# A change to a kernel

A Trainium2 kernel in raw Bass. Each change is traced through the code before it is run; then its result is given, and at the end why.

## The inputs

From the reference program:

~~~python
kernel_name = 'mk_prb_d1_jaxref_r8_b21353'
_drawn_inputs = setup_inputs
def setup_inputs(seed: int=0):
    np.random.seed(seed)
    _w = jnp.asarray
    def _L0_attn_setup():
        import jax, jax.numpy as jnp
        import numpy as np
        import math
        N_EMBED = 256
        N_HEAD = 16
        HEAD_DIM = N_EMBED // N_HEAD // 2
        LAYER = 2
        LAMBDA_INIT = 0.8 - 0.6 * math.exp(-0.3 * (LAYER - 1))
        B, T = (2, 256)
        EPS = 1e-05
        def _causal_sdpa(q, k, v):
            Tq = q.shape[2]
            scale = 1.0 / math.sqrt(q.shape[-1])
            scores = jnp.einsum('bhqd,bhkd->bhqk', q, k) * scale
            mask = jnp.tril(jnp.ones((Tq, Tq), dtype=bool))
            scores = jnp.where(mask, scores, -jnp.inf)
            probs = jax.nn.softmax(scores, axis=-1)
            return jnp.einsum('bhqk,bhkv->bhqv', probs, v)
        key = jax.random.key(seed)
        ks = jax.random.split(key, 7)
        s = 1.0 / math.sqrt(N_EMBED)
        return {'x': jax.random.normal(ks[0], (B, T, N_EMBED), dtype=jnp.float32), 'Wqkv': jax.random.normal(ks[1], (N_EMBED, 3 * N_EMBED), dtype=jnp.float32) * s, 'Wproj': jax.random.normal(ks[2], (N_EMBED, N_EMBED), dtype=jnp.float32) * s, 'lambda_q1': jax.random.normal(ks[3], (HEAD_DIM,), dtype=jnp.float32) * 0.1, 'lambda_k1': jax.random.normal(ks[4], (HEAD_DIM,), dtype=jnp.float32) * 0.1, 'lambda_q2': jax.random.normal(ks[5], (HEAD_DIM,), dtype=jnp.float32) * 0.1, 'lambda_k2': jax.random.normal(ks[6], (HEAD_DIM,), dtype=jnp.float32) * 0.1}
    _L0_attn_in = _L0_attn_setup()
    def _L0_ffn_setup():
        import jax, jax.numpy as jnp
        import numpy as np
        BF16 = jnp.bfloat16
        E4M3 = jnp.float8_e4m3fn
        FEATURES = 256
        HIDDEN = 1024
        B, S = (4, 256)
        def _qdot(x, w, out_dtype=BF16):
            return jnp.dot(x.astype(E4M3), w.astype(E4M3), preferred_element_type=out_dtype)
        key = jax.random.key(seed)
        k1, k2, k3 = jax.random.split(key, 3)
        x = jax.random.normal(k1, (B, S, FEATURES), dtype=BF16)
        w_gating = jax.random.normal(k2, (2, FEATURES, HIDDEN), dtype=jnp.float32) / np.sqrt(FEATURES)
        w_linear = jax.random.normal(k3, (HIDDEN, FEATURES), dtype=jnp.float32) / np.sqrt(HIDDEN)
        return {'x': x, 'w_gating': w_gating, 'w_linear': w_linear}
    _L0_ffn_in = _L0_ffn_setup()
    _d = {'L0_attn_x': _L0_attn_in['x'], 'L0_attn_Wqkv': _L0_attn_in['Wqkv'], 'L0_attn_Wproj': _L0_attn_in['Wproj'], 'L0_attn_lambda_q1': _L0_attn_in['lambda_q1'], 'L0_attn_lambda_k1': _L0_attn_in['lambda_k1'], 'L0_attn_lambda_q2': _L0_attn_in['lambda_q2'], 'L0_attn_lambda_k2': _L0_attn_in['lambda_k2'], 'L0_ffn_w_gating': _L0_ffn_in['w_gating'], 'L0_ffn_w_linear': _L0_ffn_in['w_linear']}
    _x0 = _d['L0_attn_x']
    _d['L0_attn_x'] = jax.random.normal(jax.random.fold_in(jax.random.key(seed), 1), (1, 1024, 256), dtype=_x0.dtype)
    del _x0
    return _d
def setup_inputs(seed=0):
    import zlib
    import numpy as np
    out = dict(_drawn_inputs(seed))
    spreads = {}
    factors = {'L0_attn_lambda_k1': 41.885, 'L0_attn_lambda_q2': 6.881, 'L0_attn_lambda_k2': 4.014}
    for name, (base, spread) in spreads.items():
        noise = np.random.default_rng([zlib.crc32(name.encode()), seed]).standard_normal(out[name].shape)
        drawn = base * np.exp(spread * noise) if base else spread * noise
        out[name] = jnp.asarray(drawn.astype(out[name].dtype))
    for name, factor in factors.items():
        out[name] = (out[name] * factor).astype(out[name].dtype)
    return out
~~~

## The kernel

This version passes the check below. Parts that the changes do not touch are left out, as marked.

~~~python
import math
from contextlib import ExitStack
import concourse.bass as bass
from concourse import mybir
ALU = mybir.AluOpType
ACT = mybir.ActivationFunctionType
AX_X = mybir.AxisListType.X
F32 = mybir.dt.float32
BF16 = mybir.dt.bfloat16
FP8 = mybir.dt.float8e4
I32 = mybir.dt.int32
P = 128
T = 1024
C = 256
TB = T // P
KC = C // P
HEADS = 16
DK = 8
DV = 16
HG = 4
J = 4
BR = 2
HID = 1024
HC = HID // P
HALF = 512
NPART = 3
ROWS = NPART * NPART * DK
ROWS_M = ROWS + NPART
VW = 32
UNIT = 3 * HALF
# ... lines 31 to 33 left out
SCALE = 1.0 / math.sqrt(DK)
NEG = -3.0e38
MARGIN = 1.02
SAFE = 40.0
PIECES = [
    [(0, 4, 0, 0), (3, 1, 384, 512), (1, 3, 128, 640), (0, 4, 512, 1024)],
    [(1, 4, 512, 0), (2, 4, 512, 512), (3, 4, 512, 1024)],
# ... lines 41 to 67 stand in the diff
    def __init__(self, eng, sem):
        self.eng, self.sem, self.base, self.n = eng, sem, 0, 0
    def mark(self, ins):
        ins.then_inc(self.sem, 1)
        self.n += 1
    def wait(self):
        self.eng.wait_ge(self.sem, self.base + self.n)
    def step(self, ins):
        self.mark(ins)
        self.wait()
# ... lines 78 to 83 left out
def diff_attention_ffn_kernel(nc, x, w_qkv, w_proj, lq1, lk1, lq2, lk2, w_gating, w_linear, out):
    x_rows = x[0].rearrange("(b p) c -> p b c", p=P)
    out_rows = out[0].rearrange("(b p) c -> p b c", p=P)
    with ExitStack() as ctx:
        def sb(name, shape, dt):
            return ctx.enter_context(nc.sbuf_tensor(name, shape, dt))
        def sem(name):
            return ctx.enter_context(nc.semaphore(name))
        ps = ctx.enter_context(nc.psum_tensor("ps", [P, 8, HALF], F32))
        probs = sb("probs", [P, STEPS, UNIT], F32)
        arena = probs[:, :, :].rearrange("p s u -> p (s u)")
        taken = [0]
        def early(words):
            at = taken[0]
# ... lines 98 to 100 left out
        w_gate = early(2 * KC * HID).rearrange("p (g k h) -> p g k h", g=2, k=KC)
        w_lin = early(HC * C).rearrange("p (c n) -> p c n", c=HC)
        parts = early(4 * NPART * T // 2).bitcast(BF16).rearrange("p (i a t) -> p i a t", i=4, a=NPART)
        max_rest = early(2 * T)[0:32, :].rearrange("p (a t) -> p a t", a=2)
        w_q = early(KC * 3 * C).rearrange("p (k n) -> p k n", k=KC)
        xn = early(TB * C).rearrange("p (b c) -> p b c", b=TB)
        hidden16 = arena[:, STEPS * UNIT - HC * T // 2:STEPS * UNIT].bitcast(BF16).rearrange(
            "p (c t) -> p c t", c=HC)
        hidden = sb("hidden", [P, HC, T], FP8)
        squares = sb("squares", [P, 4, T], BF16)
        x_sb = sb("x_sb", [P, TB, C], F32)
        xn_t = sb("xn_t", [P, KC, T], F32)
        x8 = sb("x8", [P, KC, T], FP8)
        w_gate8 = sb("w_gate8", [P, 2, KC, HID], FP8)
        w_lin8 = sb("w_lin8", [P, HC, C], FP8)
        w_p = sb("w_p", [P, 2, C], F32)
        lam_in = sb("lam_in", [P, 4, DK], F32)
        lam_w = sb("lam_w", [P, 16], F32)
        lam_junk = sb("lam_junk", [P, 2, DK], F32)
        neg_lam = sb("neg_lam", [P, 1], F32)
        stats = sb("stats", [P, TB, 6], F32)
        mean_var = sb("mean_var", [P, TB, 2], F32)
# ... lines 123 to 131 stand in the diff
        q_st = sb("q_st", [P, BR, J, T], BF16)
        k_st = sb("k_st", [P, BR, J, T], BF16)
        causal = sb("causal", [P, T], BF16)
        max_junk = sb("max_junk", [P, 2, T], BF16)
        picks = sb("picks", [P, BR, HG * BR * J], BF16)
        k_most = sb("k_most", [32, 4], F32)
        most = sb("most", [32, 2, 32], F32)
        flag = sb("flag", [1, 2], I32)
        max_now = sb("max_now", [P, BR, TB, J], F32)
        max_all = sb("max_all", [P, TB, HG * BR * J], F32)
        max_parts = sb("max_parts", [32, NPART, T], BF16)
# ... lines 143 to 145 left out
        diff_now = sb("diff_now", [P, 32, DV], F32)
        square = sb("square", [P, 32, DV], F32)
        ss_now = sb("ss_now", [P, 32], F32)
        newton = sb("newton", [P, 4, 32], F32)
        halved = sb("halved", [P, 32], I32)
# ... lines 151 to 160 stand in the diff
            "ident_set", "causal_set", "ones_set", "v_cleared", "v_ones"))
        dve_own, pool_own, act_own = sem("dve_own"), sem("pool_own"), sem("act_own")
        pool_went_on, dve_went_on = sem("pool_went_on"), sem("dve_went_on")
        dve_general = sem("dve_general")
        var_ready, root_ready, xn_ready, xt_ready, xt_out, x8_ready = (sem(n) for n in (
            "var_ready", "root_ready", "xn_ready", "xt_ready", "xt_out", "x8_ready"))
        qk_ready, hi_ready, rest_ready, mid_ready, low_ready = (sem(n) for n in (
            "qk_ready", "hi_ready", "rest_ready", "mid_ready", "low_ready"))
        v_ready, v_out = sem("v_ready"), sem("v_out")
        parts_written = [sem("parts_written0"), sem("parts_written1")]
        w8_ready, up_ready, gelu_ready, hidden_ready, down_ready, ffn_out, res_ready = (sem(n) for n in (
            "w8_ready", "up_ready", "gelu_ready", "hidden_ready", "down_ready", "ffn_out", "res_ready"))
        dots_ready, lam_exp, lam_ready = sem("dots_ready"), sem("lam_exp"), sem("lam_ready")
        st_in = [sem("stack0_in"), sem("stack1_in")]
        row_scores, row_taken, max_ready, max_t, m_written = (sem(n) for n in (
            "row_scores", "row_taken", "max_ready", "max_t", "m_written"))
        row_st_in = [sem("row_stack0_in"), sem("row_stack1_in")]
        again_in = [sem("again0_in"), sem("again1_in")]
        picks_set, squared, norms_ready, bound_ready, flag_ready, max_split, zeros_set = (sem(n) for n in (
            "picks_set", "squared", "norms_ready", "bound_ready", "flag_ready", "max_split", "zeros_set"))
        scores_ready, exp_done, masked = sem("scores_ready"), sem("exp_done"), sem("masked")
# ... lines 182 to 199 stand in the diff
            sp.dma_start(q_st[ROWS:ROWS_M, br, :, :],
                         m_dram[bass.ds(hg * (BR * J) + br * J, J)].rearrange("h a t -> a h t")
# ... lines 202 to 209 stand in the diff
                for k in range(KC):
                    sp.dma_start(w_gate[:, g, k, :], w_gating[g, k * P:(k + 1) * P, :]).then_inc(wg_in, 16)
            for n, v in enumerate((lq1, lk1, lq2, lk2)):
                sp.dma_start(lam_in[:, n, :], v.partition_broadcast(P)).then_inc(lam_in_s, 16)
            sp.dma_start(w_lin, w_linear.rearrange("(c p) n -> p c n", p=P)).then_inc(wl_in, 16)
            for j in range(J):
                for e in range(2):
# ... lines 217 to 233 stand in the diff
                for br in range(BR):
                    sp.wait_ge(st_in[br], 64)
                    sp.sem_inc(row_st_in[br], 64)
                with sp.Fori(1, HG) as i:
                    for br in range(BR):
                        sp.wait_ge(row_scores, i * (BR * J * TB) + (br - 1) * J * TB)
                        load_stack(sp, i, br, row_st_in, False)
                sp.wait_ge(row_scores, HG * BR * J * TB)
                for br in range(BR):
                    load_stack(sp, 0, br, again_in, False)
                for br in range(BR):
                    sp.wait_ge(again_in[br], 64)
                sp.wait_ge(max_split, 1)
            sp.dma_start(m_dram, max_parts[:, :, :]).then_inc(m_written, 16)
            sp.wait_ge(m_written, 16)
            for br in range(BR):
                load_m(sp, 0, br)
            with sp.Fori(1, HG) as i:
                for br in range(BR):
# ... lines 253 to 259 stand in the diff
        def _(pool):
            own = Own(pool, pool_own)
            own.step(pool.memset(ident[:, :], 0.0))
            pool.affine_select(out=ident[:, :], in_=ident[:, :], pattern=[[-1, P]], compare_op=ALU.not_equal,
                               fill=1.0, base=0, channel_multiplier=1).then_inc(ident_set, 1)
            pool.wait_ge(ident_set, 1)
            pool.memset(k_st[64:96, :, :, :], 1.0).then_inc(ones_set, 1)
            pool.wait_ge(ones_set, 1)
            own.step(pool.memset(v_all[:, :, :, :], 0.0))
            pool.memset(v_all[:, :, :, :].rearrange("p g b (j w) -> p (g b j) w", j=J)[:, :, DV:DV + 1], 1.0
                        ).then_inc(v_ones, 1)
            own.step(pool.memset(picks[:, :, :], 0.0))
            for br in range(BR):
                v = picks[:, br, :].rearrange("p (g s j) -> p g s j", g=HG, s=BR)[:, :, br, :]
                own.step(pool.memset(v, 1.0))
                own.step(pool.affine_select(out=v, in_=v, pattern=[[-J * DK, HG], [-DK, J]], compare_op=ALU.is_ge,
                                            fill=0.0, base=0, channel_multiplier=1))
                pool.affine_select(out=v, in_=v, pattern=[[J * DK, HG], [DK, J]], compare_op=ALU.is_ge,
                                   fill=0.0, base=DK - 1, channel_multiplier=-1).then_inc(picks_set, 1)
                pool.wait_ge(picks_set, br + 1)
            own.step(pool.memset(causal[:, :], 0.0))
# ... lines 281 to 288 stand in the diff
            with pool.Fori(0, HG * BR) as g:
                for n in range(STEPS):
                    if not DIAGONALS[n // J]:
                        continue
                    pool.wait_ge(exp_done, g * STEPS + n + 1)
                    pool.sem_inc(pool_went_on, 1)
                    for at, stride, count in DIAGONALS[n // J]:
                        blocks, pattern = probs[:, n, at:at + P], [[1, P]]
                        if count > 1:
                            blocks = probs[:, n, at:at + stride * count].rearrange(
                                "p (k s) -> p k s", k=count)[:, :, 0:P]
                            pattern = [[0, count], [1, P]]
                        ins = pool.affine_select(out=blocks, in_=blocks, pattern=pattern, compare_op=ALU.is_ge,
                                                 fill=0.0, base=0, channel_multiplier=-1)
                    ins.then_inc(masked, 1)
            for h in range(2):
                pool.wait_ge(ffn_out, h + 1)
                pool.tensor_tensor(x_sb[:, 4 * h:4 * h + 4, :].rearrange("p b c -> p (b c)"),
# ... lines 307 to 330 stand in the diff
                if u > 0:
                    mid(act, u - 1)
            mid(act, 7)
            act.wait_ge(v_ones, 1)
            for b in range(TB):
                act.wait_ge(v_ready, b // 2 + 1)
# ... lines 337 to 354 stand in the diff
            with act.Fori(0, HG * BR) as g:
                for n in range(STEPS):
                    act.wait_ge(scores_ready, g * STEPS + n + 1)
                    if n == 9:
                        act.wait_ge(hidden_cast, HC)
                    act.activation(probs[:, n, :], ps[:, 3 * (n % 2):3 * (n % 2) + 3, :].rearrange(
# ... lines 361 to 365 left out
            for h in range(2):
                act.wait_ge(down_ready, h + 1)
                act.activation(ffn[:, h, :], ps[:, 2 * h:2 * h + 2, :].rearrange("p b n -> p (b n)"), ACT.Copy
                               ).then_inc(ffn_out, 1)
        def bound(dve, own):
            dve.wait_ge(norms_ready, 1)
            q2 = ps[0:32, 0:2, :].rearrange("p b n -> p (b n)")
            own.step(dve.tensor_reduce(k_most[:, 0:1], ps[0:32, 2:4, :].rearrange("p b n -> p (b n)"), AX_X, ALU.max))
            dve.wait_ge(zeros_set, 1)
            dve.tensor_scalar(max_parts[:, 0, :], q2, k_most[:, 0:1], -0.5 * MARGIN, ALU.add, ALU.mult
                              ).then_inc(bound_ready, 1)
            dve.wait_ge(bound_ready, 1)
            own.step(dve.tensor_reduce(most[:, 0, 0:1], max_parts[:, 0, :], AX_X, ALU.min))
            own.step(dve.transpose(most[:, 1, :], most[:, 0, :]))
            own.step(dve.tensor_reduce(k_most[0:1, 2:3], most[0:1, 1, :], AX_X, ALU.min))
            own.step(dve.tensor_scalar(k_most[0:1, 3:4], k_most[0:1, 2:3], -SAFE / SCALE, -1.0,
                                       ALU.is_ge, ALU.mult))
            dve.tensor_scalar(flag[0:1, 0:1], k_most[0:1, 3:4], 1.0, None, ALU.add).then_inc(flag_ready, 1)
        @block.vector
        def _(dve):
# ... lines 386 to 392 stand in the diff
                    own.mark(dve.bn_aggr(mean_var[:, b, :], stats[:, b, :]))
                own.wait()
                dve.tensor_scalar(rstd[:, 0, 4 * h:4 * h + 4], mean_var[:, 4 * h:4 * h + 4, 1], EPS, None, ALU.add
                                  ).then_inc(var_ready, 1)
            stats_of(0)
            for h in range(2):
                dve.wait_ge(root_ready, h + 1)
                own.step(dve.reciprocal(rstd[:, 2, 4 * h:4 * h + 4], rstd[:, 1, 4 * h:4 * h + 4]))
                for b in range(4 * h, 4 * h + 4):
                    dve.tensor_scalar(xn[:, b, :], x_sb[:, b, :], mean_var[:, b, 0:1], rstd[:, 2, b:b + 1],
                                      ALU.subtract, ALU.mult).then_inc(xn_ready, 1)
# ... lines 404 to 424 stand in the diff
                dve.tensor_tensor(rest[:, u % 2, :], ps[:, (4 + u) % 8, :],
                                  parts[:, i, 0, h * HALF:(h + 1) * HALF], ALU.subtract).then_inc(rest_ready, 1)
# ... lines 427 to 454 stand in the diff
            dve.wait_ge(hidden_ready, len(FFN))
            for c in range(HC):
                dve.tensor_copy(hidden[:, c, :], hidden16[:, c, :], saturate=False).then_inc(hidden_cast, 1)
            dve.wait_ge(flag_ready, 1)
            with dve.If(dve.value_load(flag[0:1, 0:1], min_val=0, max_val=1) == 1):
# ... lines 460 to 462 left out
                with dve.Fori(0, HG) as i:
                    for br in range(BR):
                        for j in range(J):
                            for b in range(TB):
                                w = (br * J + j) * TB + b
                                keys = P * (b + 1)
                                dve.wait_ge(row_scores, i * (BR * J * TB) + w + 1)
                                dve.wait_ge(row_taken, i * (BR * J * TB) + w + 1)
                                dve.sem_inc(dve_went_on, 1)
                                dve.tensor_tensor_reduce(
                                    out=max_junk[:, w % 2, 0:keys],
                                    in0=ps[:, 2 * (w % 2):2 * (w % 2) + 2, :].rearrange("p b n -> p (b n)")[:, 0:keys],
                                    in1=causal[:, T - keys:T], scale=1.0, scalar=NEG, op0=ALU.add, op1=ALU.max,
                                    accum_out=max_now[:, br, b, j:j + 1]).then_inc(row_taken, 1)
                        dve.wait_ge(row_taken, i * (BR * J * TB) + (br + 1) * J * TB + 2)
# ... lines 478 to 487 left out
            dve.wait_ge(v_out, TB)
            for h in range(2):
                dve.tensor_copy(v_now[:, 4 * h:4 * h + 4, :], v_all[:, 0, 4 * h:4 * h + 4, :]).then_inc(v_set[h], 1)
            for h in range(2):
                dve.sem_inc(o_taken[h], 1)
            def take(i, br, h, last):
                dve.wait_ge(o_ready[h], i * BR + br + 1)
                dve.transpose(o_t[:, br, 16 * h:16 * h + 16, :].rearrange("p b w -> p (b w)"), ps[:, 6 + h, :]
                              ).then_inc(o_taken[h], 1)
                if br == 1 and not last:
                    dve.tensor_copy(v_now[:, 4 * h:4 * h + 4, :],
                                    v_all[:, bass.ds(i + 1, 1), 4 * h:4 * h + 4, :]).then_inc(v_set[h], 1)
            def divide(i, br, h, b):
                dve.wait_ge(o_taken[h], i * BR + br + 2)
# ... lines 502 to 518 left out
            def finish(i):
                for br in range(BR):
                    take(i, br, 0, False)
                    take(i, br, 1, False)
                    dve.wait_ge(o_taken[0], i * BR + br + 2)
# ... lines 524 to 527 left out
                for _ in range(3):
                    own.step(dve.scalar_tensor_tensor(ms_sum, root, -0.5, root, ALU.mult, ALU.mult))
                    own.step(dve.tensor_tensor(u, ms_sum, ms, ALU.mult))
                    own.step(dve.scalar_tensor_tensor(root, u, 1.5, root, ALU.add, ALU.mult))
                own.step(scale_by_root(i, both))
            def finish_last(i):
                halves = [slice(0, 16), slice(16, 32)]
# ... lines 535 to 540 left out
                for h in range(2):
                    dve.wait_ge(rms_ready, h + 1)
                    own.step(dve.reciprocal(root[:, halves[h]], u[:, halves[h]]))
                    own.step(scale_by_root(i, halves[h]))
                    dve.transpose(out_t[:, 1, h * HALF:(h + 1) * HALF],
                                  fin[:, halves[h], 2:4, :].rearrange("p b g d -> p b (g d)")).then_inc(out_t_ready, 1)
            with dve.Fori(0, HG - 1) as i:
                own.enter(i, 4 + 4 + 2 + 9 + 1)
                finish(i)
# ... lines 550 to 560 stand in the diff
            pe.wait_ge(ident_set, 1)
            def transposes(h):
                for b in range(4 * h, 4 * h + 4):
                    pe.wait_ge(xn_ready, b + 1)
                    for k in range(KC):
                        ins = pe.transpose(ps[:, 2 * h + k, (b % 4) * P:(b % 4 + 1) * P],
                                           xn[:, b, k * P:(k + 1) * P], ident[:, :])
                ins.then_inc(xt_ready, 1)
# ... lines 569 to 579 stand in the diff
            for b in range(TB):
                pe.wait_ge(rest_ready, b // 2 + 1)
                for k in range(KC):
                    ins = pe.matmul(ps[:, 4 + b // 2, (b % 2) * C:(b % 2 + 1) * C],
                                    xn_t[:, k, b * P:(b + 1) * P], w_q[:, k, 2 * C:3 * C],
# ... lines 585 to 620 stand in the diff
                        for j in range(J):
                            for b in range(TB):
                                w = (br * J + j) * TB + b
                                pe.wait_ge(row_taken, i * (BR * J * TB) + w + 1)
                                for h in range(b // 4 + 1):
                                    n = min(HALF, P * (b + 1) - h * HALF)
                                    ins = pe.matmul(ps[:, 2 * (w % 2) + h, 0:n], q_st[0:ROWS, br, j, b * P:(b + 1) * P],
                                                    k_st[0:ROWS, br, j, h * HALF:h * HALF + n], start=True, stop=True)
                                ins.then_inc(row_scores, 1)
                pe.wait_ge(max_ready, HG * BR)
                for b in range(TB):
                    ins = pe.transpose(ps[0:32, 4 + b // 4, (b % 4) * P:(b % 4 + 1) * P], max_all[:, b, :], ident[:, :])
                ins.then_inc(max_t, 1)
            def scores(i, n):
                br, u, j = n // STEPS, n % STEPS // J, n % J
# ... lines 636 to 643 stand in the diff
                    bank = 3 * (n % 2) + at // HALF
                    ins = pe.matmul(ps[:, bank, at % HALF:at % HALF + wide * P],
                                    k_st[0:ROWS_M, br, j, kb * P:(kb + 1) * P],
                                    q_st[0:ROWS_M, br, j, q0:q0 + wide * P], start=True, stop=True)
# ... lines 648 to 689 stand in the diff
                        scores(i, n + LAG)
                    else:
                        scores(i + 1, n + LAG - BR * STEPS)
                    values(i, n)
            all_units = HG * BR * STEPS
            for n in range(BR * STEPS):
                if n + LAG < BR * STEPS:
                    scores(HG - 1, n + LAG)
                if n == BR * STEPS - 4:
                    pe.wait_ge(exp_done, all_units - 1)
                    pe.wait_ge(w8_ready, 5)
                    pe.wait_ge(hidden_cast, HC)
                    for b in range(DOWN_EARLY):
                        down(b)
                values(HG - 1, n)
            pe.wait_ge(exp_done, all_units)
# ... lines 706 to 713 stand in the diff
    import numpy as np
    import concourse.bacc as bacc
    from concourse.bass_utils import run_bass_kernel_spmd
    nc = bacc.Bacc("TRN2", target_bir_lowering=False, num_devices=1)
    arrays, args = {}, []
    for name in _INS:
        a = np.ascontiguousarray(inputs[name])
        arrays[name] = a
        args.append(nc.dram_tensor(name, a.shape, mybir.dt.from_np(a.dtype), kind="ExternalInput").ap())
    out = nc.dram_tensor("out", (1, T, C), F32, kind="ExternalOutput").ap()
# ... lines 724 to 726 left out
~~~

## The check

Each version is built for the chip and then run in the instruction-level simulator with its race detector on. The run must end, and the outputs must be finite and agree with the reference within bounds. A version can fail by a data race, a semaphore race, a deadlock, NaN or inf, wrong values, a read of memory that it has not written, or a refusal by the build. The simulator fills memory that was never written with NaN and refuses most reads of bytes that still belong to an earlier tile.

## Change 1, to the kernel above

~~~diff
--- before.py
+++ after.py
@@ -41,27 +41,14 @@
     [(2, 2, 256, 0), (6, 2, 768, 256), (7, 1, 896, 512), (5, 3, 640, 640), (4, 4, 512, 1024)],
 ]
 DIAGONALS = [[(0, 512, 2), (640, 0, 1)], [], [(0, 256, 3), (640, 384, 2)]]
-VALUE_ORDER = [[0, 3, 2, 1], [0, 1, 2], [0, 4, 3, 2, 1]]
 STEPS = 12
-def value_steps():
-    steps = []
-    for u, order in enumerate(VALUE_ORDER):
-        blocks = [(u, PIECES[u][p][0], 1, PIECES[u][p][2] + P * w, PIECES[u][p][3] + P * w, u == 0 and p in (0, 3) and w == 0)
-                  for p in order for w in range(PIECES[u][p][1])]
-        for at in range(0, len(blocks), 3):
-            merged = []
-            for b in blocks[at:at + 3]:
-                if merged and merged[-1][1] == b[1] and merged[-1][4] + P * merged[-1][2] == b[4] \
-                        and merged[-1][3] // HALF == b[3] // HALF:
-                    merged[-1] = (*merged[-1][:2], merged[-1][2] + 1, *merged[-1][3:])
-                else:
-                    merged.append(b)
-            steps.append(merged)
-    return steps
-VALUE_STEPS = value_steps()
+VALUE_STEPS = [(0, 0), (0, 3), (0, 2), (0, 1), (1, 0), (1, 1), (1, 2), (2, 4), (2, 0), (2, 3), (2, 1), (2, 2)]
+OPENS = (0, 1)
 CLOSES = (8, 11)
+SECOND_KEYS = 7
+QK_UNITS = [(0, 0), (1, 0), (2, 0), (0, 1), (1, 1), (3, 0), (2, 1), (3, 1)]
 FFN = [(h, c) for h in range(2) for c in range(HC)]
-PAIR = [2, 3, 2, 3] + [0, 1, 2, 3] * 3
+PAIR = [2, 3, 0, 1, 2, 3, 0, 1, 2, 0, 1, 3, 0, 1, 2, 3]
 RING = 4
 DOWN_EARLY = 3
 class Own:
@@ -123,9 +110,8 @@
         rstd = sb("rstd", [P, 3, TB], F32)
         ident = sb("ident", [P, P], F32)
         rest = sb("rest", [P, 2, HALF], F32)
-        ring = w_gate.rearrange("p g k h -> p (g k h)").bitcast(BF16)[:, 0:3 * RING * HALF].rearrange(
-            "p (w r n) -> p w r n", w=3, r=RING)
-        gate16, gated, up16 = (ring[:, n] for n in range(3))
+        gated = w_gate.rearrange("p g k h -> p (g k h)").bitcast(BF16)[:, 0:RING * HALF].rearrange(
+            "p (r n) -> p r n", r=RING)
         ffn = rest[:, :, :].bitcast(BF16)
         v_all = sb("v_all", [P, HG, TB, J * VW], F32)
         v_now = sb("v_now", [P, TB, J * VW], F32)
@@ -151,10 +137,10 @@
         fin = xn_t[:, :, :].rearrange("p k t -> p (k t)").rearrange("p (b g d) -> p b g d", b=32, g=HG)
         out_t = squares[:, :, :].rearrange("p i t -> p (i t)").bitcast(F32).rearrange("p (h t) -> p h t", h=2)
         y = arena[:, 4 * T:6 * T].rearrange("p (b c) -> p b c", b=TB)
-        q_dram = nc.dram_tensor("q_parts", [BR, HEADS, NPART, DK, T], BF16, kind="Internal").ap()
-        k_dram = nc.dram_tensor("k_parts", [BR, HEADS, NPART, NPART, DK, T], BF16, kind="Internal").ap()
+        q_dram = nc.dram_tensor("q_parts", [BR, NPART, DK, HEADS, T], BF16, kind="Internal").ap()
+        k_dram = nc.dram_tensor("k_parts", [BR, NPART, DK, HEADS, T], BF16, kind="Internal").ap()
         m_dram = nc.dram_tensor("m_parts", [HG * BR * J, NPART, T], BF16, kind="Internal").ap()
-        x_in = [sem(f"x_in{b}") for b in range(TB)]
+        x_in = [sem(f"x_in{b}") for b in range(TB // 2)]
         wq_in, wg_in, wl_in, wp_in, lam_in_s = (sem(n) for n in (
             "wq_in", "wg_in", "wl_in", "wp_in", "lam_in_s"))
         ident_set, causal_set, ones_set, v_cleared, v_ones = (sem(n) for n in (
@@ -182,18 +168,19 @@
         o_ready = [sem("o_ready0"), sem("o_ready1")]
         o_taken = [sem("o_taken0"), sem("o_taken1")]
         v_set = [sem("v_set0"), sem("v_set1")]
-        gate_out, up_out, hidden_cast, norms_used = (sem(n) for n in ("gate_out", "up_out", "hidden_cast", "norms_used"))
+        hidden_cast = sem("hidden_cast")
         ms_ready, rms_ready, out_t_ready, y_ready, y_added, y_out = (sem(n) for n in (
             "ms_ready", "rms_ready", "out_t_ready", "y_ready", "y_added", "y_out"))
         block = ctx.enter_context(nc.Block())
-        TENSORS = [("q", 0), ("k", 0), ("q", 1), ("k", 1)]
         def load_stack(sp, hg, br, arrived, with_max):
             heads = bass.ds(hg * J, J)
+            q = q_dram[br, :, :, heads].rearrange("a d h t -> (a d) (h t)")
+            sp.dma_start(q_st[0:ROWS, br, :, :],
+                         q.unsqueeze(0).broadcast_to([NPART, NPART * DK, J * T])).then_inc(arrived[br], 16)
             for b in range(NPART):
-                sp.dma_start(q_st[24 * b:24 * b + 24, br, :, :],
-                             q_dram[br, heads].rearrange("h a d t -> (a d) h t")).then_inc(arrived[br], 16)
-            sp.dma_start(k_st[0:ROWS, br, :, :],
-                         k_dram[br, heads].rearrange("h b a d t -> (b a d) h t")).then_inc(arrived[br], 16)
+                k = k_dram[br, b, :, heads].rearrange("d h t -> d (h t)")
+                sp.dma_start(k_st[24 * b:24 * b + 24, br, :, :],
+                             k.unsqueeze(0).broadcast_to([NPART, DK, J * T])).then_inc(arrived[br], 16)
             if with_max:
                 load_m(sp, hg, br)
         def load_m(sp, hg, br):
@@ -202,8 +189,8 @@
                          ).then_inc(st_in[br], 16)
         @block.sync
         def _(sp):
-            for b in range(TB // 2):
-                sp.dma_start(x_sb[:, b, :], x_rows[:, b, :]).then_inc(x_in[b], 16)
+            for b in (0, 4):
+                sp.dma_start(x_sb[:, b:b + 2, :], x_rows[:, b:b + 2, :]).then_inc(x_in[b // 2], 16)
             for k in range(KC):
                 sp.dma_start(w_q[:, k, :], w_qkv[k * P:(k + 1) * P, :]).then_inc(wq_in, 16)
             for g in range(2):
@@ -217,17 +204,15 @@
                     sp.dma_start(w_p[32 * j + 16 * e:32 * j + 16 * e + 16, :, :],
                                  w_proj.rearrange("(p e j d) n -> e j d p n", p=2, e=2, j=J)[e, j]
                                  ).then_inc(wp_in, 16)
-            for i, (kind, br) in enumerate(TENSORS):
-                sp.wait_ge(low_ready, 4 + i + 1)
-                for a in range(NPART):
-                    if kind == "q":
-                        sp.dma_start(q_dram[br, :, a], parts[:, i, a, :]).then_inc(parts_written[br], 16)
-                    else:
-                        for r in range(NPART):
-                            sp.dma_start(k_dram[br, :, a, r], parts[:, i, a, :]).then_inc(parts_written[br], 16)
             sp.wait_ge(ones_set, 1)
             for br in range(BR):
-                sp.wait_ge(parts_written[br], 16 * (NPART + NPART * NPART))
+                for i in (2 * br, 2 * br + 1):
+                    sp.wait_ge(low_ready, QK_UNITS.index((i, 1)) + 1)
+                    to = (q_dram, k_dram)[i % 2]
+                    for a in range(NPART):
+                        sp.dma_start(to[br, a].rearrange("d h t -> h d t"), parts[:, i, a, :]
+                                     ).then_inc(parts_written[br], 16)
+                sp.wait_ge(parts_written[br], 16 * 2 * NPART)
                 load_stack(sp, 0, br, st_in, False)
             sp.wait_ge(flag_ready, 1)
             with sp.If(sp.value_load(flag[0:1, 0:1], min_val=0, max_val=1) == 1):
@@ -253,7 +238,7 @@
                     sp.wait_ge(scores_ready, i * (BR * STEPS) + (br - 1) * STEPS)
                     load_stack(sp, i, br, st_in, True)
             for b in range(TB // 2):
-                sp.wait_ge(y_added, b + 1)
+                sp.wait_ge(y_added, 2 * b + 2)
                 sp.dma_start(out_rows[:, 2 * b:2 * b + 2, :], y[:, 2 * b:2 * b + 2, :]).then_inc(y_out, 16)
             sp.wait_ge(y_out, 64)
         @block.gpsimd
@@ -281,8 +266,11 @@
             pool.affine_select(out=causal[:, T - P:T], in_=causal[:, T - P:T], pattern=[[-1, P]],
                                compare_op=ALU.is_ge, fill=NEG, base=0, channel_multiplier=1
                                ).then_inc(causal_set, 1)
+            own.step(pool.memset(most[:, :, :], 0.0))
+            pool.memset(max_parts[:, :, :], 0.0).then_inc(zeros_set, 1)
             for u in range(8):
-                i, cols = u % 4, slice(u // 4 * HALF, (u // 4 + 1) * HALF)
+                i, h = QK_UNITS[u]
+                cols = slice(h * HALF, (h + 1) * HALF)
                 pool.wait_ge(hi_ready, u + 1)
                 pool.tensor_tensor(squares[:, i, cols], parts[:, i, 0, cols], parts[:, i, 0, cols], ALU.mult
                                    ).then_inc(squared, 1)
@@ -307,24 +295,24 @@
                                    x_sb[:, 4 * h:4 * h + 4, :].rearrange("p b c -> p (b c)"),
                                    ffn[:, h, :], ALU.add).then_inc(res_ready, 1)
         def mid(act, u):
-            i, h = u % 4, u // 4
+            i, h = QK_UNITS[u]
             act.wait_ge(rest_ready, u + 1)
             act.activation(parts[:, i, 1, h * HALF:(h + 1) * HALF], rest[:, u % 2, :], ACT.Copy
                            ).then_inc(mid_ready, 1)
         @block.scalar
         def _(act):
             own = Own(act, act_own)
-            for b in range(TB // 2, TB):
-                act.dma_start(x_sb[:, b, :], x_rows[:, b, :]).then_inc(x_in[b], 16)
+            for b in (2, 6):
+                act.dma_start(x_sb[:, b:b + 2, :], x_rows[:, b:b + 2, :]).then_inc(x_in[b // 2], 16)
             for h in range(2):
                 act.wait_ge(var_ready, h + 1)
                 act.activation(rstd[:, 1, 4 * h:4 * h + 4], rstd[:, 0, 4 * h:4 * h + 4], ACT.Sqrt).then_inc(root_ready, 1)
-            for h in range(2):
                 act.wait_ge(xt_ready, h + 1)
-                act.activation(xn_t[:, :, h * HALF:(h + 1) * HALF], ps[:, 2 * h:2 * h + 2, :], ACT.Copy
-                               ).then_inc(xt_out, 1)
+                for k in range(KC):
+                    act.activation(xn_t[:, k, h * HALF:(h + 1) * HALF], ps[:, 2 * h + k, :], ACT.Copy
+                                   ).then_inc(xt_out, 1)
             for u in range(8):
-                i, h = u % 4, u // 4
+                i, h = QK_UNITS[u]
                 cols = slice(h * HALF, (h + 1) * HALF)
                 act.wait_ge(qk_ready, u + 1)
                 act.activation(parts[:, i, 0, cols], ps[:, (4 + u) % 8, :], ACT.Copy).then_inc(hi_ready, 1)
@@ -337,18 +325,12 @@
                 act.activation(v_all[:, :, b, :].rearrange("p g (j w) -> p g j w", j=J)[:, :, :, 0:DV],
                                ps[:, 4 + b // 2, (b % 2) * C:(b % 2 + 1) * C].rearrange(
                                    "p (g j d) -> p g j d", g=HG, j=J), ACT.Copy).then_inc(v_out, 1)
-            for s in range(len(FFN) + 1):
-                if s < len(FFN):
-                    act.wait_ge(up_ready, s + 1)
-                    if s >= RING:
-                        act.wait_ge(gelu_ready, s - RING + 1)
-                    act.activation(gate16[:, s % RING, :], ps[:, 2 * PAIR[s], :], ACT.Copy).then_inc(gate_out, 1)
-                if s > 0:
-                    act.wait_ge(gate_out, s)
-                    if s > RING:
-                        act.wait_ge(hidden_ready, s - RING)
-                    act.activation(gated[:, (s - 1) % RING, :], gate16[:, (s - 1) % RING, :], ACT.Gelu_apprx_tanh
-                                   ).then_inc(gelu_ready, 1)
+            for n in range(len(FFN)):
+                act.wait_ge(up_ready, n + 1)
+                if n >= RING:
+                    act.wait_ge(hidden_ready, n - RING + 1)
+                act.activation(gated[:, n % RING, :], ps[:, 2 * PAIR[n], :], ACT.Gelu_apprx_tanh
+                               ).then_inc(gelu_ready, 1)
             act.wait_ge(dots_ready, 2)
             act.activation(lam_w[:, 2:4], lam_w[:, 0:2], ACT.Exp).then_inc(lam_exp, 1)
             act.wait_ge(hidden_ready, len(FFN))
@@ -386,7 +368,7 @@
             own = Own(dve, dve_own)
             def stats_of(h):
                 for b in range(4 * h, 4 * h + 4):
-                    dve.wait_ge(x_in[b], 16)
+                    dve.wait_ge(x_in[b // 2], 16)
                     own.mark(dve.bn_stats(stats[:, b, :], x_sb[:, b, :]))
                 own.wait()
                 for b in range(4 * h, 4 * h + 4):
@@ -404,21 +386,17 @@
                 if h == 0:
                     stats_of(1)
             for h in range(2):
-                dve.wait_ge(xt_out, h + 1)
+                dve.wait_ge(xt_out, (h + 1) * KC)
                 dve.tensor_copy(x8[:, :, h * HALF:(h + 1) * HALF], xn_t[:, :, h * HALF:(h + 1) * HALF],
                                 saturate=False).then_inc(x8_ready, 1)
-            dve.wait_ge(wg_in, 64)
-            for g in range(2):
-                for k in range(KC):
-                    dve.tensor_copy(w_gate8[:, g, k, :], w_gate[:, g, k, :], saturate=False).then_inc(w8_ready, 1)
             def low(u):
-                i, h = u % 4, u // 4
+                i, h = QK_UNITS[u]
                 dve.wait_ge(mid_ready, u + 1)
                 cols = slice(h * HALF, (h + 1) * HALF)
                 dve.tensor_tensor(parts[:, i, 2, cols], rest[:, u % 2, :], parts[:, i, 1, cols], ALU.subtract
                                   ).then_inc(low_ready, 1)
             for u in range(8):
-                i, h = u % 4, u // 4
+                i, h = QK_UNITS[u]
                 if u >= 2:
                     dve.wait_ge(low_ready, u - 1)
                 dve.wait_ge(hi_ready, u + 1)
@@ -427,28 +405,22 @@
                 if u > 0:
                     low(u - 1)
             low(7)
-            dve.wait_ge(wl_in, 16)
-            dve.tensor_copy(w_lin8[:, :, :], w_lin, saturate=False).then_inc(w8_ready, 1)
+            dve.wait_ge(wg_in, 64)
+            for g in range(2):
+                for k in range(KC):
+                    dve.tensor_copy(w_gate8[:, g, k, :], w_gate[:, g, k, :], saturate=False).then_inc(w8_ready, 1)
             dve.wait_ge(lam_in_s, 64)
             for n in range(2):
                 dve.tensor_tensor_reduce(out=lam_junk[:, n, :], in0=lam_in[:, 2 * n, :], in1=lam_in[:, 2 * n + 1, :],
                                          scale=1.0, scalar=0.0, op0=ALU.mult, op1=ALU.add,
                                          accum_out=lam_w[:, n:n + 1]).then_inc(dots_ready, 1)
-            dve.memset(max_parts[:, :, :], 0.0).then_inc(zeros_set, 1)
-            own.step(dve.memset(most[:, :, :], 0.0))
             bound(dve, own)
-            for s in range(len(FFN) + 1):
-                if s < len(FFN):
-                    dve.wait_ge(up_ready, s + 1)
-                    if s >= RING:
-                        dve.wait_ge(hidden_ready, s - RING + 1)
-                    dve.tensor_copy(up16[:, s % RING, :], ps[:, 2 * PAIR[s] + 1, :]).then_inc(up_out, 1)
-                if s > 0:
-                    h, c = FFN[s - 1]
-                    dve.wait_ge(up_out, s)
-                    dve.wait_ge(gelu_ready, s)
-                    dve.tensor_tensor(hidden16[:, c, h * HALF:(h + 1) * HALF], up16[:, (s - 1) % RING, :],
-                                      gated[:, (s - 1) % RING, :], ALU.mult).then_inc(hidden_ready, 1)
+            dve.wait_ge(wl_in, 16)
+            dve.tensor_copy(w_lin8[:, :, :], w_lin, saturate=False).then_inc(w8_ready, 1)
+            for n, (h, c) in enumerate(FFN):
+                dve.wait_ge(gelu_ready, n + 1)
+                dve.tensor_tensor(hidden16[:, c, h * HALF:(h + 1) * HALF], ps[:, 2 * PAIR[n] + 1, :],
+                                  gated[:, n % RING, :], ALU.mult).then_inc(hidden_ready, 1)
             dve.wait_ge(lam_exp, 1)
             own.step(dve.tensor_tensor(lam_w[:, 4:5], lam_w[:, 3:4], lam_w[:, 2:3], ALU.subtract))
             own.step(dve.tensor_scalar(neg_lam[:, :], lam_w[:, 4:5], -LAMBDA_INIT, None, ALU.add))
@@ -550,11 +522,10 @@
                 own.leave(HG - 1)
             dve.transpose(out_t[:, 0, :], fin[:, :, 0:2, :].rearrange("p b g d -> p b (g d)")).then_inc(out_t_ready, 1)
             finish_last(HG - 1)
-            for b in range(TB // 2):
-                dve.wait_ge(res_ready, b // 2 + 1)
+            for b in range(TB):
+                dve.wait_ge(res_ready, b // 4 + 1)
                 dve.wait_ge(y_ready, b + 1)
-                dve.tensor_tensor(y[:, 2 * b:2 * b + 2, :].rearrange("p b c -> p (b c)"), ps[:, 4 + b, :],
-                                  x_sb[:, 2 * b:2 * b + 2, :].rearrange("p b c -> p (b c)"), ALU.add
+                dve.tensor_tensor(y[:, b, :], ps[:, 4 + b // 2, (b % 2) * C:(b % 2 + 1) * C], x_sb[:, b, :], ALU.add
                                   ).then_inc(y_added, 1)
         @block.tensor
         def _(pe):
@@ -569,11 +540,11 @@
             transposes(0)
             pe.wait_ge(wq_in, 32)
             for u in range(8):
-                i, h = u % 4, u // 4
+                i, h = QK_UNITS[u]
                 if u == 1:
                     transposes(1)
-                pe.wait_ge(xt_out, h + 1)
                 for k in range(KC):
+                    pe.wait_ge(xt_out, h * KC + k + 1)
                     ins = pe.matmul(ps[:, (4 + u) % 8, :], w_q[:, k, i * P:(i + 1) * P],
                                     xn_t[:, k, h * HALF:(h + 1) * HALF], start=(k == 0), stop=(k == KC - 1))
                 ins.then_inc(qk_ready, 1)
@@ -585,36 +556,34 @@
                                     start=(k == 0), stop=(k == KC - 1))
                 if b % 2 == 1:
                     ins.then_inc(v_ready, 1)
-            pe.wait_ge(rest_ready, 8)
-            pe.wait_ge(picks_set, BR)
-            pe.wait_ge(squared, 8)
-            for t in range(2):
-                for half in range(2):
-                    for br in range(BR):
-                        ins = pe.matmul(ps[0:32, 2 * t + half, :], picks[:, br, :],
-                                        squares[:, 2 * br + t, half * HALF:(half + 1) * HALF],
-                                        start=(br == 0), stop=(br == BR - 1))
-            ins.then_inc(norms_ready, 1)
+                if b == 5:
+                    pe.wait_ge(rest_ready, 8)
+                    pe.wait_ge(picks_set, BR)
+                    pe.wait_ge(squared, 8)
+                    for t in range(2):
+                        for half in range(2):
+                            for br in range(BR):
+                                ins = pe.matmul(ps[0:32, 2 * t + half, :], picks[:, br, :],
+                                                squares[:, 2 * br + t, half * HALF:(half + 1) * HALF],
+                                                start=(br == 0), stop=(br == BR - 1))
+                    ins.then_inc(norms_ready, 1)
             pe.wait_ge(x8_ready, 2)
             pe.wait_ge(w8_ready, 4)
-            for s, (h, c) in enumerate(FFN):
-                if s == 0:
-                    pe.wait_ge(v_out, TB)
-                if s == 4:
+            for n, (h, c) in enumerate(FFN):
+                if n < 2:
+                    pe.wait_ge(v_out, TB // 2 * (n + 1))
+                elif n < 4:
                     pe.wait_ge(bound_ready, 1)
-                if s in (2, 3) or s >= 6:
-                    before = s - 2 if s < 4 else s - 4
-                    pe.wait_ge(gate_out, before + 1)
-                    pe.wait_ge(up_out, before + 1)
+                else:
+                    pe.wait_ge(hidden_ready, max(m for m in range(n) if PAIR[m] == PAIR[n]) + 1)
                 for g in range(2):
                     for k in range(KC):
-                        ins = pe.matmul(ps[:, 2 * PAIR[s] + g, :], w_gate8[:, g, k, c * P:(c + 1) * P],
+                        ins = pe.matmul(ps[:, 2 * PAIR[n] + g, :], w_gate8[:, g, k, c * P:(c + 1) * P],
                                         x8[:, k, h * HALF:(h + 1) * HALF], start=(k == 0), stop=(k == KC - 1))
                 ins.then_inc(up_ready, 1)
             pe.wait_ge(flag_ready, 1)
             with pe.If(pe.value_load(flag[0:1, 0:1], min_val=0, max_val=1) == 1):
-                pe.wait_ge(gate_out, len(FFN))
-                pe.wait_ge(up_out, len(FFN))
+                pe.wait_ge(hidden_ready, len(FFN))
                 with pe.Fori(0, HG) as i:
                     for br in range(BR):
                         pe.wait_ge(row_st_in[br], i * 64 + 64)
@@ -636,8 +605,7 @@
                 if n % STEPS == 0:
                     pe.wait_ge(st_in[br], i * 80 + 80)
                 if isinstance(i, int) and i == 0 and n < 2:
-                    pe.wait_ge(gate_out, len(FFN) - 2 + n)
-                    pe.wait_ge(up_out, len(FFN) - 2 + n)
+                    pe.wait_ge(hidden_ready, len(FFN) - 2 + n)
                 else:
                     pe.wait_ge(exp_done, i * (BR * STEPS) + n - 1)
                 for kb, wide, q0, at in PIECES[u]:
@@ -648,42 +616,38 @@
                 ins.then_inc(scores_ready, 1)
             def values(i, n):
                 br, m = n // STEPS, n % STEPS
-                u = m // 4
+                u, p = VALUE_STEPS[m]
+                kb, wide, q0, at = PIECES[u][p]
+                half = q0 // HALF
                 if u == 1:
                     pe.wait_ge(exp_done, i * (BR * STEPS) + br * STEPS + 2 * J)
                 else:
                     pe.wait_ge(masked, i * (BR * 2 * J) + br * 2 * J + (J if u == 0 else 2 * J))
                 if m < 2:
                     pe.wait_ge(o_taken[m], i * BR + br + 1)
-                if br == 0 and m in (0, 8):
-                    pe.wait_ge(v_set[m // 8], i + 1)
-                for k, (_, kb, wide, q0, at, opens) in enumerate(VALUE_STEPS[m]):
-                    half = q0 // HALF
-                    closes = (m == CLOSES[0] and k == 0) or (m == CLOSES[1] and k == len(VALUE_STEPS[m]) - 1)
-                    for j in range(J):
-                        ins = pe.matmul(ps[32 * j:32 * j + 32, 6 + half, q0 % HALF:q0 % HALF + wide * P],
-                                        v_now[:, kb, 32 * j:32 * j + 32], probs[:, u * J + j, at:at + wide * P],
-                                        start=opens, stop=closes, skip_group_check=True)
-                    if closes:
-                        ins.then_inc(o_ready[half], 1)
+                if br == 0 and m in (0, SECOND_KEYS):
+                    pe.wait_ge(v_set[m // SECOND_KEYS], i + 1)
+                for j in range(J):
+                    ins = pe.matmul(ps[32 * j:32 * j + 32, 6 + half, q0 % HALF:q0 % HALF + wide * P],
+                                    v_now[:, kb, 32 * j:32 * j + 32], probs[:, u * J + j, at:at + wide * P],
+                                    start=(m in OPENS), stop=(m in CLOSES), skip_group_check=True)
+                if m in CLOSES:
+                    ins.then_inc(o_ready[half], 1)
             def down(b):
                 for c in range(HC):
                     ins = pe.matmul(ps[:, b // 2, (b % 2) * C:(b % 2 + 1) * C], hidden[:, c, b * P:(b + 1) * P],
                                     w_lin8[:, c, :], start=(c == 0), stop=(c == HC - 1))
                 if b % 4 == 3:
                     ins.then_inc(down_ready, 1)
-            def project(h):
-                pe.wait_ge(out_t_ready, h + 2)
+            def project(h, p):
                 for b in range(4 * h, 4 * h + 4):
-                    for p in range(2):
-                        ins = pe.matmul(ps[:, 4 + b // 2, (b % 2) * C:(b % 2 + 1) * C], out_t[:, p, b * P:(b + 1) * P],
-                                        w_p[:, p, :], start=(p == 0), stop=(p == 1))
-                    if b % 2 == 1:
+                    ins = pe.matmul(ps[:, 4 + b // 2, (b % 2) * C:(b % 2 + 1) * C], out_t[:, p, b * P:(b + 1) * P],
+                                    w_p[:, p, :], start=(p == 0 and b % 2 == 0), stop=(p == 1), skip_group_check=True)
+                    if p == 1:
                         ins.then_inc(y_ready, 1)
             for n in range(LAG):
                 scores(0, n)
-            pe.wait_ge(gate_out, len(FFN))
-            pe.wait_ge(up_out, len(FFN))
+            pe.wait_ge(hidden_ready, len(FFN))
             with pe.Fori(0, HG - 1) as i:
                 for n in range(BR * STEPS):
                     if n + LAG < BR * STEPS:
@@ -706,8 +670,14 @@
             for b in range(DOWN_EARLY, TB):
                 down(b)
             pe.wait_ge(wp_in, 16 * 8)
-            for h in range(2):
-                project(h)
+            pe.wait_ge(out_t_ready, 1)
+            project(0, 0)
+            for h in range(2):
+                pe.wait_ge(o_taken[h], HG * BR + 1)
+            project(1, 0)
+            for h in range(2):
+                pe.wait_ge(out_t_ready, h + 2)
+                project(h, 1)
 _INS = ["L0_attn_x", "L0_attn_Wqkv", "L0_attn_Wproj", "L0_attn_lambda_q1", "L0_attn_lambda_k1",
         "L0_attn_lambda_q2", "L0_attn_lambda_k2", "L0_ffn_w_gating", "L0_ffn_w_linear"]
 def kernel(**inputs):
~~~

### Trace

1. Hunks, in order.
 - Tables: `VALUE_STEPS` becomes twelve single pieces; `OPENS`, `SECOND_KEYS` and `QK_UNITS` are new; `PAIR` changes.
 - Buffers: `gated` alone remains in the `w_gate` bytes; `gate16` and `up16` go. `q_dram` and `k_dram` get new layouts. `x_in` has 4 semaphores. `gate_out`, `up_out` and `norms_used` go.
 - sync: `load_stack` broadcasts from DRAM; part writes go per `br`; the `y_added` count doubles.
 - gpsimd: zeroes `most` and `max_parts`, increments `zeros_set`.
 - scalar: `xt_out` per `k`; gelu straight from PSUM.
 - vector: casts reordered; product straight from PSUM; final add per `b`.
 - tensor: norms move inside the V loop; FFN waits on `hidden_ready`; `values` takes one piece; `project` is split by `p` with `y_ready` per `b`.

2. Do the DRAM stacks keep their rows? `q_dram[br, :, :, heads]` as `(a d) (h t)` has one row stride, HEADS*T, so 24 rows broadcast three times fill 72 partitions: row 24b+8a+d holds q part a. The k loop puts part b in rows 24b to 24b+23, repeated over a. That is the old pairing. Increments are one q plus three k, 64, matching `sp.wait_ge(st_in[br], 64)`; `load_m` makes 80. Writes: `to[br, a].rearrange("d h t -> h d t")` matches partition 8h+d. Waits use index((0,1))+1=4, then 5, 7, 8; each `(i,0)` comes earlier in `QK_UNITS`. Six writes give 96 = `16 * 2 * NPART`. Closed.

3. Can probs overwrite `parts` while branch 1 is still being stored? `parts` covers words 6144 to 12288, steps 4 to 7. The first scores wait `st_in[0]` at 80, whose last 16 come from `load_m`, issued only after sync passed both `parts_written` waits. Ordered.

4. Input and normalisation. `x_in[0]` and `[2]` are filled by sync, `[1]` and `[3]` by scalar, 16 each. Scalar now takes Sqrt 0, then `xt_ready` 1, then Sqrt 1. `xt_ready` 1 needs xn 0 to 3, which need only root 0; vector's `stats_of(1)` needs only x. No cycle. Matmul u=0 waits `xt_out` 1 and 2. Unit 3, `(0,1)`, waits 3 and 4, so banks 0 to 3, which the transposes used, are evacuated before units 4 to 7 write them.

5. Norms after b=5: `rest_ready` 8 means units 4 to 7 in banks 0 to 3 have been read by scalar and vector. `ins.then_inc(v_ready, 1)` for b=5 comes before `ins` is reassigned. The pool's squares need only `hi_ready`. `most` is finished by `own.step` before the `max_parts` memset that gives `zeros_set`, and vector waits for that before touching either. Closed.

6. FFN banks. n=0 uses pair 2, banks 4 and 5, after `v_out` 4, which covers V blocks 0 to 3; n=1 uses 6 and 7 after 8. n=2 and 3 use banks 0 to 3 after `bound_ready`, with the bank 2 and 3 reduction stepped before it. n=4 (pair 2) waits `hidden_ready` 1; n=11 (pair 3, last at 5) waits 6; n=15 waits 12. `hidden_ready` follows gelu, so both banks have been read. Scalar reads bank 2P and vector 2P+1, different banks. Slots of `gated`: n=4 waits `hidden_ready` 1. `gated` covers the first 1024 words of `w_gate`, whose casts end before `w8_ready` 4, which tensor awaited. The vector product has one PSUM input, as the Trainium skill's PSUM page requires.

7. Does dropping the bf16 rounding of gate and up break values? It changes some FP8 roundings of hidden by one step; the effect on the FFN is on the order of a per cent. The bound is not printed; a small risk remains.

8. First scores: FFN 12, 13, 14, 15 hold banks 0-1, 2-3, 4-5, 6-7. Score 0 uses 0 to 2 after `hidden_ready` 14; score 1 uses 3 to 5 after 15. Values use 6 and 7 after 16. All covered.

9. Values. m=0 opens bank 6 over 512 columns; m=1 opens bank 7. Half 0 then gets keys 1 (m=2), 3 (m=3) and 2 (m=8), and closes at 8. Half 1 gets keys 1, 2, 3, 4, 5, 6, 7 and closes at 11. Keys 4 and above start at m=7, where `v_set[1]` is awaited; after m=8 no key below 4 is read, so refilling `v_now` 0 to 3 is safe. Unit u=2 now starts at m=7, so scores up to 11 must already be issued, needing LAG of at least 4. LAG's definition is left out, so this is not settled here.

10. Projection accumulation. `start=(p == 0 and b % 2 == 0)`: b=0 clears all of bank 4's bits; b=1 without start finds columns 256 to 511 clear and overwrites; p=1 adds to both. Banks 4 and 5 are free after `exp_done` for all units. Banks 6 and 7 wait `o_taken` at 9: one initial plus eight takes. `out_t_ready` 1 is the transpose of `out_t[:, 0, :]`. The sums are right.

11. Do the result reads respect banks? Tensor, in `project(0, 1)`: b=0 writes `ps[:, 4, 0:256]`, then `ins.then_inc(y_ready, 1)` gives 1; b=1 at once writes `ps[:, 4, 256:512]`, giving 2. Vector at b=0 waits `res_ready` 1 and `dve.wait_ge(y_ready, b + 1)`, that is 1, then reads `ps[:, 4, 0:256]`. Nothing makes tensor's b=1 matmul wait for that read, nor the read for that matmul.

12. Is disjointness of columns enough? All 128 partitions, hence all four quadrants, are touched on both sides. The Trainium skill's PSUM page says two engines in the same bank and quadrant collide even at disjoint columns, and that guarding must be by bank. The removed code incremented only at `b % 2 == 1` and added 512 columns at once, so vector met a finished bank.

13. Could another wait close it? `res_ready` comes from the pool after `ffn_out` and says nothing of the projection. Between b=0 and b=1 tensor has no wait at all; the next is `out_t_ready` 3 after b=3. The pattern repeats for b=2/3 in bank 5, 4/5 in bank 6, 6/7 in bank 7. Sync's count is consistent: `y_added` 2b+2.

14. Weighing: the unordered PSUM access to one bank at the final add is present for every even b, whatever the timing. LAG and the altered FFN rounding are weaker and rest on unseen facts. The forecast is a data race: a PSUM bank conflict between the tensor write for odd b and the vector read for even b.

Verdict before the run: it fails with a data race (chance of passing: 7 in 100).

### Result

The version failed with a data race.

~~~text
PsumBankConflict: PSUM bank conflict (core 0): DVE READ(ps) and the earlier PE WRITE(ps) both use PSUM bank 4, partitions 0-31, and nothing orders them: the earlier instruction is PE instruction #962 and engine DVE is only synchronized with PE instructions through #961.
Prior Instruction I-2512 :  PE Matmult out=[dt.float32@ps_set+2304:[[4096, 128], [1, 256]]] in=[dt.float32@w_p_set+256:[[512, 128], [1, 256]], dt.float32@squares_set+1152:[[2048, 128], [1, 128]]] start_tensor_calc=False stop_tensor_calc=True tile_size=(128, 128) tile_position=(0, 0)  update:S[y_ready]++1
Current Instruction I-1328 : DVE TensorTensor wait:S[y_ready]>=1 out=[dt.float32@probs_set+4096:[[18432, 128], [1, 256]]] in=[dt.float32@ps_set+2048:[[4096, 128], [1, 256]], dt.float32@x_sb_set:[[2048, 128], [1, 256]]] op=AluOpType.add  update:S[y_added]++1
~~~

## Trying a fix

Steps 11 and 12 found this. PE instruction #962 is the `p == 1` matmul for `b=1`, writing bank 4 at ps+2304; DVE, released by `y_ready` 1 and synchronized through #961, reads ps+2048. The read must wait until both halves of its bank are finished.

~~~diff
--- before.py
+++ after.py
@@ -525,5 +525,5 @@
             for b in range(TB):
                 dve.wait_ge(res_ready, b // 4 + 1)
-                dve.wait_ge(y_ready, b + 1)
+                dve.wait_ge(y_ready, b // 2 * 2 + 2)
                 dve.tensor_tensor(y[:, b, :], ps[:, 4 + b // 2, (b % 2) * C:(b % 2 + 1) * C], x_sb[:, b, :], ALU.add
                                   ).then_inc(y_added, 1)
~~~

Vector now waits for `y_ready` 2, 2, 4, 4, 6, 6, 8, 8, so each read of banks 4 to 7 follows the last matmul into that bank. Tensor makes eight increments and waits for no `y_added`, so no deadlock arises, and sync's counts stay right. The additions and writes remain per block. What remains is the altered FP8 rounding in the FFN against an unprinted bound, which the race may have hidden; that weighs little. Chance of passing: 90 in 100.

The patched version passed the check.

The pass confirms that waiting for both blocks of a bank orders the final adds, and that no further fault shows in the check; the patched version was not run on a chip. The patch cures the fault. It gives up only the overlap of an even block's add with its odd neighbour's matmul, which is the conflict itself. An increment of `y_ready` at odd b, with the waits recounted, would be another place to mend. The read did not have to come after both halves, as was said before the run: the odd block's last matmul could instead wait, through `y_added`, for the even block's add.

## Why change 1 failed

Different engines must be ordered by PSUM bank and quadrant, even at disjoint columns; the rule comes from the message and the Trainium skill's PSUM page. Before the change, `if b % 2 == 1:` withheld the increment until a bank was complete, and one add took the whole bank. On a chip an overlap raises `PSUM_COLLISION`, and reads mostly return wrong data (not run).

The trace in hindsight. The forecast was right; steps 11 and 12 decided it.

Step 9 rested on the left-out definition of LAG, and step 7 on an unprinted bound with an estimate of "on the order of a per cent". The patched version keeps both pieces of code, so the deadlock doubt is settled for the simulator, and the rounding stays within the check there. It also keeps the p=0/p=1 split with `start=(p == 0 and b % 2 == 0)`, which step 10 traced as sound.

Step 13's further pairs in banks 5, 6 and 7 follow from the same loop, but the message names bank 4 only. The patched wait covers all four banks.

To carry over. When a consumer of PSUM is split into pieces smaller than a bank, check that each piece is still ordered, before or after, against every other engine's access to that bank and quadrant, not just against accesses to the columns it reads.
